# Rescheduling of the Vector and Pool engines' steady-state tile body: LN2 statistics, weight-check pieces and the last low parts of the hidden operands

A Trainium2 kernel in raw Bass, reviewed for correctness before it was run.

## The reference

~~~python
import numpy as np
import jax
import jax.numpy as jnp
def _softmax(x, axis=-1):
    return jax.nn.softmax(x, axis=axis)
def _gelu(x):
    return jax.nn.gelu(x, approximate=True)
def _silu(x):
    return jax.nn.silu(x)
def _sigmoid(x):
    return jax.nn.sigmoid(x)
def _layernorm(x, axis=-1, eps=1e-05):
    m = jnp.mean(x, axis=axis, keepdims=True)
    v = jnp.var(x, axis=axis, keepdims=True)
    return (x - m) / jnp.sqrt(v + eps)
def _scatter_add(tgt, idx, src, axis=0):
    return tgt.at[idx].add(src)
def _segment_sum(src, seg, n):
    return jax.ops.segment_sum(src, seg, n)
kernel_name = 'mk_prb_d1_jaxref_r4_f3f054'
def setup_inputs(seed: int=0):
    np.random.seed(seed)
    _w = jnp.asarray
    def _L0_attn_setup():
        import jax, jax.numpy as jnp
        import numpy as np
        LN_EPS = 1e-05
        def _phi(x):
            return jax.nn.elu(x) + 1.0
        key = jax.random.key(seed)
        ks = jax.random.split(key, 5)
        B, N, D = (4, 2048, 256)
        s = 1.0 / np.sqrt(D)
        return {'H': jax.random.normal(ks[0], (B, N, D), dtype=jnp.float32), 'W_qkv': jax.random.normal(ks[1], (3 * D, D), dtype=jnp.float32) * s, 'b_qkv': jax.random.normal(ks[2], (3 * D,), dtype=jnp.float32) * 0.01, 'W_proj': jax.random.normal(ks[3], (D, D), dtype=jnp.float32) * s, 'b_proj': jax.random.normal(ks[4], (D,), dtype=jnp.float32) * 0.01, 'gamma': jnp.ones((D,), dtype=jnp.float32), 'beta': jnp.zeros((D,), dtype=jnp.float32)}
    _L0_attn_in = _L0_attn_setup()
    def _L0_ffn_setup():
        import jax, jax.numpy as jnp
        import numpy as np
        D_IN, D_HID = (256, 1024)
        def _ternary(key, shape):
            return jax.random.randint(key, shape, -1, 2).astype(jnp.float32)
        def _tlin(x, w, s):
            return jnp.einsum('bsi,oi->bso', x, w) * s
        key = jax.random.key(seed)
        ks = jax.random.split(key, 12)
        inv = lambda fan: 1.0 / np.sqrt(fan).astype(np.float32)
        return {'x': jax.random.normal(ks[0], (4, 512, D_IN), dtype=jnp.float32), 'w1_w': _ternary(ks[1], (D_HID, D_IN)), 'w1_s': jax.random.uniform(ks[2], (D_HID,), dtype=jnp.float32) * inv(D_IN), 'w2_w': _ternary(ks[3], (D_HID, D_IN)), 'w2_s': jax.random.uniform(ks[4], (D_HID,), dtype=jnp.float32) * inv(D_IN), 'h1_w': _ternary(ks[5], (D_HID, D_HID)), 'h1_s': jax.random.uniform(ks[6], (D_HID,), dtype=jnp.float32) * inv(D_HID), 'h2_w': _ternary(ks[7], (D_HID, D_HID)), 'h2_s': jax.random.uniform(ks[8], (D_HID,), dtype=jnp.float32) * inv(D_HID), 'w3_w': _ternary(ks[9], (D_IN, D_HID)), 'w3_s': jax.random.uniform(ks[10], (D_IN,), dtype=jnp.float32) * inv(D_HID)}
    _L0_ffn_in = _L0_ffn_setup()
    _d = {'L0_attn_H': _L0_attn_in['H'], 'L0_attn_W_qkv': _L0_attn_in['W_qkv'], 'L0_attn_b_qkv': _L0_attn_in['b_qkv'], 'L0_attn_W_proj': _L0_attn_in['W_proj'], 'L0_attn_b_proj': _L0_attn_in['b_proj'], 'L0_attn_gamma': _L0_attn_in['gamma'], 'L0_attn_beta': _L0_attn_in['beta'], 'L0_ffn_w1_w': _L0_ffn_in['w1_w'], 'L0_ffn_w1_s': _L0_ffn_in['w1_s'], 'L0_ffn_w2_w': _L0_ffn_in['w2_w'], 'L0_ffn_w2_s': _L0_ffn_in['w2_s'], 'L0_ffn_h1_w': _L0_ffn_in['h1_w'], 'L0_ffn_h1_s': _L0_ffn_in['h1_s'], 'L0_ffn_h2_w': _L0_ffn_in['h2_w'], 'L0_ffn_h2_s': _L0_ffn_in['h2_s'], 'L0_ffn_w3_w': _L0_ffn_in['w3_w'], 'L0_ffn_w3_s': _L0_ffn_in['w3_s']}
    _x0 = _d['L0_attn_H']
    _d['L0_attn_H'] = jax.random.normal(jax.random.fold_in(jax.random.key(seed), 1), (16, 512, 256), dtype=_x0.dtype)
    del _x0
    return _d
def reference(L0_attn_H, L0_attn_W_qkv, L0_attn_b_qkv, L0_attn_W_proj, L0_attn_b_proj, L0_attn_gamma, L0_attn_beta, L0_ffn_w1_w, L0_ffn_w1_s, L0_ffn_w2_w, L0_ffn_w2_s, L0_ffn_h1_w, L0_ffn_h1_s, L0_ffn_h2_w, L0_ffn_h2_s, L0_ffn_w3_w, L0_ffn_w3_s):
    def _L0_attn_ref(H, W_qkv, b_qkv, W_proj, b_proj, gamma, beta):
        import jax, jax.numpy as jnp
        import numpy as np
        LN_EPS = 1e-05
        def _phi(x):
            return jax.nn.elu(x) + 1.0
        B, N, D = H.shape
        num_heads = 16
        head_dim = D // num_heads
        residual = H
        qkv = jnp.einsum('bnd,ed->bne', H, W_qkv) + b_qkv
        qkv = qkv.reshape(B, N, 3, num_heads, head_dim).transpose(2, 0, 3, 1, 4)
        q, k, v = (qkv[0], qkv[1], qkv[2])
        q = _phi(q)
        k = _phi(k)
        kv = jnp.einsum('bhnd,bhnv->bhdv', k, v)
        k1 = k.sum(axis=2)
        qkv_out = jnp.einsum('bhnd,bhdv->bhnv', q, kv)
        qk1 = jnp.sum(q * k1[:, :, None, :], axis=-1, keepdims=True)
        out = qkv_out / jnp.clip(qk1, 1e-06, None)
        out = out.reshape(B, N, D)
        out = jnp.einsum('bnd,ed->bne', out, W_proj) + b_proj
        mu = out.mean(axis=-1, keepdims=True)
        var = out.var(axis=-1, keepdims=True)
        out = (out - mu) * jax.lax.rsqrt(var + LN_EPS) * gamma + beta
        return out + residual
    def _L0_ffn_ref(x, w1_w, w1_s, w2_w, w2_s, h1_w, h1_s, h2_w, h2_s, w3_w, w3_s):
        import jax, jax.numpy as jnp
        import numpy as np
        D_IN, D_HID = (256, 1024)
        def _ternary(key, shape):
            return jax.random.randint(key, shape, -1, 2).astype(jnp.float32)
        def _tlin(x, w, s):
            return jnp.einsum('bsi,oi->bso', x, w) * s
        h = jax.nn.silu(_tlin(x, w1_w, w1_s)) * _tlin(x, w2_w, w2_s)
        h = jax.nn.gelu(_tlin(h, h1_w, h1_s), approximate=False)
        h = jax.nn.gelu(_tlin(h, h2_w, h2_s), approximate=False)
        return _tlin(h, w3_w, w3_s)
    x = L0_attn_H
    xn = _layernorm(x, axis=-1)
    x = x + _L0_attn_ref(xn, L0_attn_W_qkv, L0_attn_b_qkv, L0_attn_W_proj, L0_attn_b_proj, L0_attn_gamma, L0_attn_beta) + _L0_ffn_ref(xn, L0_ffn_w1_w, L0_ffn_w1_s, L0_ffn_w2_w, L0_ffn_w2_s, L0_ffn_h1_w, L0_ffn_h1_s, L0_ffn_h2_w, L0_ffn_h2_s, L0_ffn_w3_w, L0_ffn_w3_s)
    return x
_drawn_inputs = setup_inputs
def setup_inputs(seed=0):
    import zlib
    import numpy as np
    out = dict(_drawn_inputs(seed))
    spreads = {'L0_attn_gamma': (1.0, 0.2), 'L0_attn_beta': (0.0, 0.1)}
    factors = {}
    for name, (base, spread) in spreads.items():
        noise = np.random.default_rng([zlib.crc32(name.encode()), seed]).standard_normal(out[name].shape)
        drawn = base * np.exp(spread * noise) if base else spread * noise
        out[name] = jnp.asarray(drawn.astype(out[name].dtype))
    for name, factor in factors.items():
        out[name] = (out[name] * factor).astype(out[name].dtype)
    return out
~~~

## The kernel before

This version passed the check below.

Parts that the change does not touch are left out, as marked.

~~~python
import concourse.bass as bass
from concourse import mybir
F32 = mybir.dt.float32
F32R = mybir.dt.float32r
U32 = mybir.dt.uint32
I32 = mybir.dt.int32
F16 = mybir.dt.float16
BF16 = mybir.dt.bfloat16
ALU = mybir.AluOpType
ACT = mybir.ActivationFunctionType
AX_X = mybir.AxisListType.X
P = 128
B, N, D = 16, 512, 256
HID = 1024
HEADS = 16
TC = N // P
DC = D // P
HC = HID // P
EPS = 1e-5
LIFT = 4096.0
F_HID = 2 * DC * HID
F_OUT = F_HID + 2 * HC * HID
W_GATE = 0
W_UP = W_GATE + DC * HID
W_OUT = W_UP + DC * HID
HK = HC // 2
HT = N // 2
BLOCK_COLS = HK * 2 * P
SETS = 4
A11, A12, A21, A22 = range(4)
PRODUCTS = 7
X_OF = {1: "B11", 2: "B21", 3: "B22", 4: "T4", 5: "T1", 6: "T2", 7: "T3"}
RAW_OF = {1: A11, 2: A12, 4: A22}
ORDER = (1, 5, 6, 7, 2, 3, 4)
PAIRED = tuple((s, i) for p in range(2) for i in ORDER for s in (2 * p, 2 * p + 1))
RING_PARTS = ((0, 1), (1, 2), (3, 2), (5, 2))
SUM_FOR = (5, 7, 6, 3)
READ_BY_SUM = {A22: 1, A21: 2, A11: 3, A12: 4}
SUM_READ_BY = {0: 3, 2: 4}
PLAIN = ((A11, "B11", "C11"), (A11, "B12", "C12"), (A21, "B11", "C21"), (A21, "B12", "C22"),
         (A12, "B21", "C11"), (A12, "B22", "C12"), (A22, "B21", "C21"), (A22, "B22", "C22"))
PLAIN_BLOCKS = (A11, A21, A12, A22)
PLAIN_BANK = ({"C11": 4, "C12": 5, "C21": 0, "C22": 1}, {"C11": 2, "C12": 3, "C21": 4, "C22": 5},
              {"C11": 0, "C12": 1, "C21": 2, "C22": 3}, {"C11": 4, "C12": 5, "C21": 1, "C22": 2})
PLAIN_PLACE = ({A11: 0, A21: 1, A12: 2, A22: 3}, {A11: 4, A21: 5, A12: 6, A22: 0},
               {A11: 1, A21: 2, A12: 3, A22: 4}, {A11: 5, A21: 6, A12: 1, A22: 2})
PLAIN_READ = ({}, {A22: (0, 1)}, {A11: (0, 3), A21: (0, 5), A12: (0, 7), A22: (1, 1)},
              {A11: (1, 3), A21: (1, 5), A12: (2, 1), A22: (2, 3)})
PLAIN_FREE = ((1, 7), (3, 7), (2, 7), (3, 3))
PLAIN_G = {"B11": 0, "B12": 2, "B21": 3, "B22": 4}
PLAIN_H = {"B11": 1, "B12": 5, "B21": 6, "B22": 0}
PLAIN_HI = ("G0B11", "G0B12", "G0B2", "G1B11", "G1B12", "G1B2", "H0B11", "H0B12", "H0B21", "H0B22", "H1B11", "H1B12",
            "H1B21", "H1B22", "O0C11", "O0C12", "O0C21", "O0C22", "O1C11", "O1C12", "O1C21", "O1C22")
PLAIN_LO = ("G0B11", "G0B12", "G1B11", "G1B12", "G0B21", "G1B21", "G0B22", "G1B22", "H0B11", "H0B12", "H0B21",
            "H0B22", "H1B11", "H1B12", "H1B21", "H1B22", "O0C11", "O0C12", "O0C21", "O0C22", "O1C11", "O1C12",
            "O1C21", "O1C22")
PLAIN_GELU = ("0C11", "0C12", "0C21", "0C22", "1C11", "1C12", "1C21", "1C22", "2C11", "2C12", "2C21", "2C22",
              "3C11", "3C12", "3C21", "3C22")
BANKS = ((4, 2, 0), (5, 3, 1)) * 2
ADDS = tuple(f"{2 * p + s}{c}" for p in range(2) for c in ("u", "w", "C22", "C12", "C21") for s in range(2))
GELUS = ("0C22", "0C11", "1C11", "1C22", "0C12", "1C12", "0C21", "1C21",
         "2C22", "3C22", "2C11", "3C11", "2C12", "3C12", "2C21", "3C21")
OUT_BANKS = (4, 0)
SLOTS = 7
A_SLOT = {"B11": 0, "T1": 1, "T3": 2, "B21": 3, "B22": 4, "T2": 5, "T4": 6}
H_SLOT = {"B11": 0, "T2": 1, "T3": 2, "B22": 3, "B21": 4, "T1": 5, "T4": 6}
VALUE_AT = {"B11": "T1", "B12": "T3", "T1": "T2", "T2": "T4", "T3": "T3", "T4": "T4", "B21": "B21", "B22": "B22"}
BLOCK_OF = {"C11": "B11", "C12": "B12", "C21": "B21", "C22": "B22"}
O_SLOT = {"C11": 0, "C12": 1, "C21": 2, "C22": 3}
V_GATE, V_UP, V_HID1, V_HID2, V_BQ = 0, HC, 2 * HC, 3 * HC, 4 * HC
V_COLS = 4 * HC + DC
R_OUT, R_GAMMA, R_BETA, R_BPROJ, R_BKV = 0, D, 2 * D, 3 * D, 4 * D
R_COLS = 6 * D
WARM_UP = 5
TURNS = B - 2
ALL_BLOCKS = SETS * (PRODUCTS + 1) * BLOCK_COLS
BLOCKS_PER_TURN, GATE_PER_TURN, OUT_PER_TURN = ALL_BLOCKS // TURNS, F_HID // TURNS, HC * D // TURNS
CHECKS = 6
CHECK_COLS = -(-(BLOCKS_PER_TURN + GATE_PER_TURN + OUT_PER_TURN) // CHECKS)
LAST_BLOCKS = BLOCKS_PER_TURN - (CHECKS - 1) * CHECK_COLS
assert 0 < LAST_BLOCKS and LAST_BLOCKS + GATE_PER_TURN + OUT_PER_TURN <= CHECK_COLS
REST = ((ALL_BLOCKS - TURNS * BLOCKS_PER_TURN, TURNS * BLOCKS_PER_TURN),
        (F_HID - TURNS * GATE_PER_TURN, TURNS * GATE_PER_TURN),
        (HC * D - TURNS * OUT_PER_TURN, F_OUT + TURNS * OUT_PER_TURN))
assert 0 < min(n for n, _ in REST) and sum(n for n, _ in REST) <= CHECK_COLS
GATE_ORDER = (0, 4, 1, 5, 2, 6, 3, 7)
GATE_PAIRS = 3
LO_FIRST_GROUPS = (1, 3, 6)
HI_FIRST, LO_FIRST = (0, 1), (1, 0)
(A_T0, A_T1,
 A_Q0, A_Q1,
 A_C0, A_C1, A_C2, A_C3,
 A_KV0, A_KV1,
 A_S0, A_S1, A_S2, A_S3,
 A_R0, A_R1,
 A_P0, A_P1) = range(18)
A_STEPS = A_P1 + 1
HH = HEADS // DC
VW = P + 2
KW = P + HH
HI = ("G0B11", "G0T1", "G0B2", "G0T2", "G0T4", "G1B11", "G0T3", "G1T1", "G1T2", "G1B2", "G1T3", "G1T4",
      "H0B22", "H0B11", "H1B11", "H1B22", "H0T1", "H1T1", "H0T2", "H1T2", "H0T3", "H1T3", "H0B21", "H1B21", "H0T4", "H1T4",
      "O0C22", "O1C22", "O0C11", "O1C11", "O0C12", "O1C12", "O0C21", "O1C21")
LO = ("G0B11", "G0T1", "G0T2", "G1B11", "G1T1", "G0T3", "G1T2", "G1T3", "G0B21", "G1B21", "G0B22", "G1B22", "G0T4", "G1T4",
      "H0B11", "H1B11", "H0T1", "H1T1", "H0T2", "H1T2", "H0B22", "H1B22", "H0T3", "H1T3", "H0T4", "H1T4", "H0B21", "H1B21",
      "O0C22", "O1C22", "O0C11", "O1C11", "O0C12", "O1C12", "O0C21", "O1C21")
DVE_T = ("G0T1", "G0T2", "G0T3", "G0T4", "G1T1", "G1T2", "G1T3", "G1T4", "H0T1", "H1T1", "H0T2", "H1T2", "H0T3", "H1T3", "H0T4", "H1T4")
class Count:
    def __init__(self, sem, per, credit=0, unit=1):
        self.sem, self.per, self.credit, self.unit = sem, per, credit, unit
    def at(self, t, n):
        return t * (self.per * self.unit) + (self.credit + n + 1) * self.unit
class Named(Count):
    def __init__(self, sem, names, first=1):
        super().__init__(sem, len(names), -first * len(names))
        self.names = names
    def after(self, t, name):
        return self.sem, self.at(t, self.names.index(name))
def block_kernel(nc, H, w_ffn, w_attn, vecs, rows, consts, out):
    x_dram = H.rearrange("b (c p) d -> b p c d", c=TC)
    qkv_dram = w_attn[:, 0:DC * 3 * D].rearrange("p (k o) -> p k o", k=DC)
    out_halves = out.rearrange("b (h c p) d -> (b h) p c d", h=2, p=P)
    blocks_dram = nc.dram_tensor("weight_blocks", (P, SETS * (PRODUCTS + 1) * BLOCK_COLS), F32, kind="Internal").ap()
    top = [-(-nc.sbuf_base // 64) * 64]
    def sb(name, shape, dtype=F32, at=None):
        size = 4
        for n in shape[1:]:
            size *= n
        if dtype in (F16, BF16):
            size //= 2
        if at is None:
            at = top[0]
            top[0] += -(-size // 32) * 32
        return nc.alloc_sbuf_tensor_at(name, shape, dtype, offset=at)
    w_at = top[0]
    w = sb("w_ffn", [P, W_OUT], F32R)
    w_full = sb("w_ffn_full", [P, W_OUT], at=w_at)
    ring_at = top[0]
    ring = sb("hidden_weights", [P, PRODUCTS, HK, 2 * P], F32R)
    ring_full = sb("hidden_weights_full", [P, PRODUCTS, HK, 2 * P], at=ring_at)
    wqkv = sb("wqkv_parts", [P, 2, DC, 3 * D], F32R)
    wproj = sb("wproj_parts", [P, 2, 2, D], F32R)
    rowv = sb("row_vectors", [P, R_COLS])
    vec = sb("vectors", [P, V_COLS])
    const = sb("constants", [P, 2 * P + HEADS // DC])
    ones = sb("ones", [P, 1])
    xnT_at = top[0]
    xnT = sb("xnT", [P, DC, 2, N], F32R)
    warm = sb("warm_up_zeros", [P, N], at=xnT_at)
    pair_bytes = 2 * SLOTS * 2 * HT * 4
    o_bytes = 2 * 4 * 2 * HT * 4
    ha_at = top[0]
    ha = sb("operands_a", [P, HK, SLOTS, 2, HT], F32R)
    ha_values = sb("values_a", [P, HK, SLOTS, 2, HT], at=ha_at)
    ha_short = sb("lo_a_in_16_bits", [P, HK, SLOTS, 2, 2 * HT], F16, at=ha_at)
    top[0] = max(top[0], ha_at + pair_bytes + 2 * o_bytes)
    hg = [sb(f"hidden_out_{p}", [P, 2, 4, 2, HT], F32R, at=ha_at + pair_bytes + p * o_bytes) for p in range(2)]
    hg_short = [sb(f"lo_out_in_16_bits_{p}", [P, 2, 4, 2, 2 * HT], F16, at=ha_at + pair_bytes + p * o_bytes) for p in range(2)]
    hg_values = [sb(f"values_out_{p}", [P, 2, 4, 2, HT], at=ha_at + pair_bytes + p * o_bytes) for p in range(2)]
    hb_at = top[0]
# ... lines 161 to 203 left out
    ps = nc.alloc_psum_tensor("ps", [P, 8, N], F32)
# ... lines 205 to 217 left out
    def operands(group):
        buf, pair, slot = {"G0": (ha, 0, A_SLOT), "G1": (ha, 1, A_SLOT),
                           "H0": (hb, 0, H_SLOT), "H1": (ha, 0, H_SLOT)}[group]
        return buf[:, 2 * pair:2 * pair + 2], slot
    def values(group):
        buf, pair, slot = {"G0": (ha_values, 0, A_SLOT), "G1": (ha_values, 1, A_SLOT),
                           "H0": (hb_values, 0, H_SLOT), "H1": (ha_values, 0, H_SLOT)}[group]
        return buf[:, 2 * pair:2 * pair + 2], slot
    def hi_part(group, block):
# ... lines 227 to 231 left out
    def short_lo_part(group, block):
        buf, pair, slot = {"G0": (ha_short, 0, A_SLOT), "G1": (ha_short, 1, A_SLOT),
                           "H0": (hb_short, 0, H_SLOT), "H1": (ha_short, 0, H_SLOT)}[group]
        return buf[:, 2 * pair:2 * pair + 2, slot[block], 1, 0:HT]
    def high_halves(weights):
# ... lines 237 to 240 left out
    def sem(name):
        return nc.alloc_semaphore(name)
# ... lines 243 to 332 left out
    ln1_var = Count(sem("ln1_var_and_mean"), 2, -2)
    ln2_var = Count(sem("ln2_var_and_mean"), 2)
    ln2_stat = Count(sem("ln2_statistics"), 2 * TC)
    ln2_norm = Count(sem("ln2_normalised"), TC)
    ln2_step = Count(sem("ln2_gain_shift_sum"), 3)
    ln1_root = Count(sem("ln1_rstd_and_shift"), 3, -3)
    ln2_root = Count(sem("ln2_rstd_and_shift"), 2)
    def bank_read(t, step):
        count, n = {A_T0: (xnT_split, 0), A_T1: (xnT_split, 1), A_Q0: (q_read, 0), A_Q1: (q_read, 1),
# ... lines 342 to 362 left out
    def plain_operand(group, block):
        buf, full, short, pair = {"G0": (ha, ha_values, ha_short, 0), "G1": (ha, ha_values, ha_short, 1),
                                  "H0": (hb, hb_values, hb_short, 0), "H1": (ha, ha_values, ha_short, 0)}[group]
        slot = (PLAIN_G if group[0] == "G" else PLAIN_H)[block]
        two = slice(2 * pair, 2 * pair + 2)
        value_slot = A_SLOT["T1"] if group[0] == "G" and block == "B11" else slot
        return buf[:, two, slot, 0, :], short[:, two, slot, 1, 0:HT], full[:, two, value_slot, 1, :]
    def hi_made(t, group, block):
        name = "B2" if group[0] == "G" and block in ("B21", "B22") else block
        return hi.after(t, group + name)
    def lo_made(t, group, block):
# ... lines 374 to 376 left out
    def value_made(t, group, block):
        which = int(group[1])
        if group[0] == "G":
            o = 2 * which + 1 + (HK if block in ("B21", "B22") else 0)
            return h_made.sem, h_made.at(t, GATE_ORDER.index(o))
        return gelu.after(t, f"{which}C{block[1:]}")
    def lo_place_free(t, group, block):
        return {"T1": lo_made(t, group, "B11"), "T2": lo_made(t, group, "T1"),
                "B21": difference_made(t, group, "T4"), "B22": difference_made(t, group, "T3")}[block]
    def halves(tmp, c):
        return tmp[:, c * D:(c + 1) * D].rearrange("p (h n) -> p h n", h=DC)
# ... lines 388 to 431 left out
    with block:
        @block.sync
        def _(sp):
# ... lines 435 to 521 left out
            def body_of(first):
                checking = first == 0
                def body(t, more):
                    if checking and more:
                        load_piece(t - 1, 0)
                    elif checking:
                        load_rest()
                    else:
                        refill_all(t, 0)
                    if more:
                        load_x(t + 1, first)
                    if checking and more:
                        load_piece(t - 1, 1)
                        load_piece(t - 1, 2)
                        load_piece(t - 1, 3)
                        load_piece(t - 1, 4)
                        load_piece(t - 1, 5)
                    if not checking:
                        refill_all(t, 1)
                        refill_all(t, 2)
                        if more:
                            refill_all(t, 3)
                    store_out(t, first, checking and not more)
                return body
            def prologue(t):
# ... lines 547 to 566 left out
        def _(pool):
# ... lines 568 to 572 left out
            pool.wait_ge(s_ones_row, 1)
            def inverse_root(t, which, var, root):
                pool.wait_ge(var.sem, var.at(t, 1))
                tt(rstd[which][:], vare[which][:], power[:], ALU.pow).then_inc(root.sem, 1)
                pool.wait_ge(root.sem, root.at(t, 0))
                tt(shift[which][:], mean_neg[which][:], rstd[which][:], ALU.mult).then_inc(root.sem, 1)
            def ln1(t):
                inverse_root(t, 0, ln1_var, ln1_root)
                tt(rstd_and_one[:], rstd[0][:], ones_row[:], ALU.add).then_inc(ln1_root.sem, 1)
            def refill(t, turn, g):
                pool.wait_ge(*ring_part_free(t, turn, g))
                if g == 0 and turn % 2 == 1:
                    pair = (turn + 1) % SETS // 2
                    pool.wait_ge(s_copied[2 * pair], 64)
                    pool.wait_ge(s_copied[2 * pair + 1], 64)
                pool.sem_inc(refill_begun.sem, 1)
                pool.dma_start(of_ring(ring, g), part_weights((turn + 1) % SETS, g)).then_inc(ring_loaded[g].sem, 16)
            def first_block(set_, b):
                if b in PLAIN_READ[set_]:
                    of_set, old = next((i, o) for i in range(set_ - 1, -1, -1) for o in PLAIN_BLOCKS
                                       if PLAIN_PLACE[i][o] == PLAIN_PLACE[set_][b])
                    pool.wait_ge(s_sums[of_set], READ_BY_SUM[old])
                    step, n = PLAIN_READ[set_][b]
                    pool.wait_ge(*plain_prod.after(0, f"{step}{n}"))
                pool.dma_start(ring[:, PLAIN_PLACE[set_][b]], hidden_block(set_, b)).then_inc(s_first[set_][b], 16)
            def second_tile(g):
                step, n = PLAIN_FREE[g]
                pool.wait_ge(*plain_prod.after(0, f"{step}{n}"))
                pool.wait_ge(s_sums[SETS - 1], 4)
                for at in range(4):
                    pool.wait_ge(s_stored[0][at], 16)
                pool.wait_ge(s_copied[0], 64)
                pool.wait_ge(s_copied[1], 64)
                pool.dma_start(of_ring(ring, g), part_weights(0, g)).then_inc(ring_loaded[g].sem, 16)
            def first_body():
                for b in PLAIN_BLOCKS:
                    first_block(1, b)
                first_block(2, A11)
                first_block(2, A21)
                first_block(2, A12)
                first_block(2, A22)
                first_block(3, A11)
                first_block(3, A21)
                ln1(1)
                inverse_root(0, 1, ln2_var, ln2_root)
                first_block(3, A12)
                first_block(3, A22)
                for n in range(4):
                    pool.wait_ge(s_stored[SETS - 1][n], 16)
                pool.wait_ge(s_sums[SETS - 1], 4)
                pool.dma_start(w_out[:], w_ffn[:, F_OUT:]).then_inc(s_w_out, 16)
                for g in (0, 2, 3, 1):
                    second_tile(g)
            def body_of(first):
                def body(t, more):
                    filling = first == 0
                    if filling:
                        refill(t, 0, 0)
                        refill(t, 0, 1)
                        refill(t, 0, 2)
                        refill(t, 0, 3)
                        refill(t, 1, 0)
                        refill(t, 1, 1)
                    if more:
                        ln1(t + 1)
                    if filling:
                        refill(t, 1, 2)
                        refill(t, 1, 3)
                        refill(t, 2, 0)
                    inverse_root(t, 1, ln2_var, ln2_root)
                    if filling:
                        refill(t, 2, 1)
                        refill(t, 2, 2)
                        refill(t, 2, 3)
                    if first == 0 and more:
                        refill(t, 3, 0)
                        refill(t, 3, 1)
                        refill(t, 3, 2)
                        refill(t, 3, 3)
                return body
            def prologue(t):
                for half in range(2):
                    two = slice(2 * half, 2 * half + 2)
                    pool.wait_ge(s_first_var, half + 1)
                    tt(rstd[0][:, two], vare[0][:, two], power[:, two], ALU.pow).then_inc(s_first_rstd, 1)
                pool.wait_ge(s_q_raw, 16)
                pool.dma_start(w[:], w_ffn[:, 0:F_HID]).then_inc(s_w_gate, 16)
                for b in PLAIN_BLOCKS:
                    first_block(0, b)
            over_tiles(pool, 0, prologue, body_of(0), first_body)
            second_pass_if_needed(pool, lambda: over_tiles(pool, B, ln1, body_of(B)))
        @block.tensor
        def _(pe):
            pe.wait_ge(s_zeros, 1)
            for i in range(WARM_UP):
                nc.tensor.matmul(att_bank(A_P0), warm[:, 0:P], warm[:], start=True, stop=True).then_inc(s_warm, 1)
            mm = nc.tensor.matmul
            def three(bank, wh, wl, xh, xl, first, last):
                mm(bank, wl, xh, start=first, stop=False)
                mm(bank, wh, xl, start=False, stop=False)
                return mm(bank, wh, xh, start=False, stop=last)
            def first_transposes():
                for n, k in enumerate((0, 1, 2, 3)):
                    if k < 2:
                        pe.wait_ge(xn_made.sem, xn_made.at(0, k + 2))
                    else:
                        pe.wait_ge(s_xn_half, k - 1)
                    for c in range(DC):
                        r = nc.tensor.transpose(att_bank(A_T0 + c)[:, k * P:(k + 1) * P], xn[:, k, c * P:(c + 1) * P], ident)
                        if n == TC - 1:
                            r.then_inc(att_ready.sem, 1)
            def transposes(t, c):
                if c == 0:
                    pe.wait_ge(xn_made.sem, xn_made.at(t, TC - 1))
                pe.wait_ge(*bank_read(t - 1, A_P0 + c))
                bank = att_bank(A_T0 + c)
                for k in range(TC):
                    r = nc.tensor.transpose(bank[:, k * P:(k + 1) * P], xn[:, k, c * P:(c + 1) * P], ident)
                r.then_inc(att_ready.sem, 1)
            def q_step(t, c):
                pe.wait_ge(*bank_read(t, A_T0 + c))
                bank = att_bank(A_Q0 + c)
                cols = slice(c * P, (c + 1) * P)
                for k in range(DC):
                    if c == 0:
                        pe.wait_ge(xnT_split.sem, xnT_split.at(t, k))
# ... lines 699 to 747 left out
            def run(first, full):
# ... lines 749 to 772 left out
                def quarter_product(t, s, i, g, part, begins=False, ends=False):
                    block_of_b = X_OF[i]
                    group = (("G0", "G1") if s < 2 else ("H0", "H1"))[g]
                    firsts = (1, 6, 5)
                    lasts = (2, 4, 3)
# ... lines 778 to 806 left out
                def plain_product(s, n):
# ... lines 808 to 811 left out
                    pe.wait_ge(s_first[s][a], 16)
                    groups = ("G0", "G1") if s < 2 else ("H0", "H1")
                    order = LO_FIRST if s % 2 == 1 and n % 2 == 0 else HI_FIRST
                    for part in order:
# ... lines 816 to 1022 left out
        def _(act):
# ... lines 1024 to 1056 left out
            def ln2_normalise(t):
                act.wait_ge(ln2_root.sem, ln2_root.at(t, 1))
                for c in range(TC):
                    nc.scalar.activation(pn[:, c, :], pn[:, c, :], ACT.Identity, scale=rstd[1][:, c:c + 1],
# ... lines 1061 to 1065 left out
            def hi_of_lower(t, group):
                act.wait_ge(*value_made(t, group, "B22"))
                buf, slot = operands(group)
                two = slice(slot["B21"], slot["B22"] + 1)
                nc.scalar.activation(buf[:, :, two, 0, :], values(group)[0][:, :, two, 1, :],
                                     ACT.Copy, scale=LIFT).then_inc(hi.sem, 1)
# ... lines 1072 to 1135 left out
            def plain_hi_of_lower(group):
                pair = int(group[1])
                act.wait_ge(h_made.sem, h_made.at(0, GATE_ORDER.index(2 * pair + 1 + HK)))
                two = slice(PLAIN_G["B21"], PLAIN_G["B22"] + 1)
                nc.scalar.activation(ha[:, 2 * pair:2 * pair + 2, two, 0, :], ha_values[:, 2 * pair:2 * pair + 2, two, 1, :],
                                     ACT.Copy, scale=LIFT).then_inc(plain_hi.sem, 1)
# ... lines 1142 to 1158 left out
            def first_body():
# ... lines 1160 to 1176 left out
                for c in ("C11", "C12", "C21", "C22"):
                    plain_gelu_of(0, c)
                    plain_hi_of("H0", BLOCK_OF[c])
                for c in ("C11", "C12", "C21", "C22"):
                    plain_gelu_of(1, c)
                    plain_hi_of("H1", BLOCK_OF[c])
                ln1_apply(1)
                ln2_normalise(0)
# ... lines 1185 to 1196 left out
            def body(t, more):
# ... lines 1198 to 1222 left out
                gelu_of(t, 0, "C22")
                hi_of_block(t, "H0", "B22")
                gelu_of(t, 0, "C11")
                gelu_of(t, 1, "C11")
                gelu_of(t, 1, "C22")
                hi_of_block(t, "H0", "B11")
                hi_of_block(t, "H1", "B11")
                hi_of_block(t, "H1", "B22")
                gelu_of(t, 0, "C12")
                gelu_of(t, 1, "C12")
                hi_of_difference(t, "H0", "T1")
                hi_of_difference(t, "H1", "T1")
                gelu_of(t, 0, "C21")
                gelu_of(t, 1, "C21")
                hi_of_difference(t, "H0", "T2")
                hi_of_difference(t, "H1", "T2")
                keep_first(t, 2)
                keep_first(t, 3)
                hi_of_difference(t, "H0", "T3")
                hi_of_difference(t, "H1", "T3")
                if more:
                    act.wait_ge(att_ready.sem, att_ready.at(t, A_P1))
                    ln1_apply(t + 1)
                hi_of_block(t, "H0", "B21")
                hi_of_block(t, "H1", "B21")
                hi_of_difference(t, "H0", "T4")
                hi_of_difference(t, "H1", "T4")
                if more:
                    transposed_hi(t + 1, 0)
# ... lines 1252 to 1279 left out
        def _(dve):
# ... lines 1281 to 1373 left out
            def gated(t, o):
                n = GATE_ORDER.index(o)
                dve.wait_ge(silu_made.sem, silu_made.at(t, n))
                if isinstance(t, int) and t == 0 and n == 0:
                    dve.wait_ge(s_lowered, 1)
                first = A_SLOT[VALUE_AT["B11"]] if o < HK else A_SLOT[VALUE_AT["B21"]]
                two = lambda ap: ap.rearrange("p (h n) -> p h n", h=2)
                v.scalar_tensor_tensor(out=ha_values[:, o % HK, first:first + 2, 1, :], in0=two(gate_bank(o, 1)),
                                       scalar=vec[:, V_UP + o:V_UP + o + 1], in1=two(gate[:, n % 2, :]),
                                       op0=ALU.mult, op1=ALU.mult).then_inc(h_made.sem, 1)
            def lo(t, group, block, full):
                dve.wait_ge(*hi_made(t, group, block))
                if block in ("T1", "T2", "B21", "B22"):
                    dve.wait_ge(*lo_place_free(t, group, block))
                part = lo_part(group, block) if full else short_lo_part(group, block)
# ... lines 1389 to 1413 left out
            def t2(t, group):
                if group == "H1":
                    dve.wait_ge(*prod.after(t, "1P4"))
                if group[0] == "G":
# ... lines 1418 to 1423 left out
            def t4(t, group):
                dve.wait_ge(*value_made(t, group, "B21"))
                dve.wait_ge(*lo_made(t, group, "T2"))
                difference(t, group, "T4", "B21", "T2")
            def sum_into(t, s, i, dst, kept):
                dve.wait_ge(*prod.after(t, f"{s}P{i}"))
# ... lines 1430 to 1444 left out
            def add_c21(t, s):
                sum_into(t, s, 4, 0, 0)
            def ln2_stats(t):
                for half in range(2):
                    dve.wait_ge(att_ready.sem, att_ready.at(t, A_P0 + half))
# ... lines 1450 to 1452 left out
                for c in range(TC):
                    if c % 2 == 0:
                        dve.wait_ge(o_made.sem, o_made.at(t, c // 2))
                    v.bn_stats(bn[:, c, :], pn[:, c, :]).then_inc(ln2_stat.sem, 1)
                aggregate(t, 1, ln2_stat, ln2_var)
            def ln2_gain_and_shift(t):
                row = lambda r: rowv[:, r:r + D].unsqueeze(1).to_broadcast([P, TC, D])
# ... lines 1460 to 1496 left out
            def clear_low():
# ... lines 1498 to 1500 left out
                dve.wait_ge(s_low0, 1)
            def check_piece(turn, j):
                dve.wait_ge(piece_checked.sem, piece_checked.at(turn, j - 1))
                dve.wait_ge(piece_loaded[j].sem, piece_loaded[j].at(turn, 0))
# ... lines 1505 to 1573 left out
            def run(first):
                checking = first == 0
                def prologue(t):
                    if checking:
                        first_ln1_stats()
                        first_shift(0)
# ... lines 1580 to 1586 left out
                    transposed_lo(t, 1)
                    if checking:
                        split_kv_weights()
                        lower_scales()
# ... lines 1591 to 1593 left out
                    put_ones(t)
                    if checking:
                        dve.wait_ge(s_bias_kv, 16)
                    z_step(t, 0)
# ... lines 1598 to 1604 left out
                def first_body():
# ... lines 1606 to 1626 left out
                    swap(0, 1)
                    plain_lo_of("G0", "B21")
                    plain_lo_of("G1", "B21")
                    plain_lo_of("G0", "B22")
                    plain_lo_of("G1", "B22")
# ... lines 1632 to 1640 left out
                    sum_of_weights(1, 3)
                    plain_lo_of("H0", "B11")
                    plain_lo_of("H0", "B12")
                    plain_lo_of("H0", "B21")
                    plain_lo_of("H0", "B22")
                    ln2_stats(0)
                    ln1_stats(1)
                    plain_lo_of("H1", "B11")
                    plain_lo_of("H1", "B12")
                    sum_of_weights(2, 0)
                    sum_of_weights(2, 1)
                    plain_lo_of("H1", "B21")
                    plain_lo_of("H1", "B22")
                    sum_of_weights(2, 2)
                    sum_of_weights(2, 3)
# ... lines 1656 to 1678 left out
                    z_step(1, 2)
                    z_step(1, 3)
                    phi_k(1, 0)
                    phi_k(1, 1)
                    phi_k(1, 2)
                    phi_k(1, 3)
                    output(0, 1)
                    clear_low()
                def body(t, more):
                    gated(t, 0)
                    gated(t, 4)
                    cut_kv(t, 0)
                    gated(t, 1)
                    cut_kv(t, 1)
                    t1(t, "G0")
                    lo(t, "G0", "B11", first > 0)
                    gated(t, 5)
                    lo(t, "G0", "T1", first > 0)
                    t2(t, "G0")
                    normalise(t, 0)
                    gated(t, 2)
                    t3(t, "G0")
                    lo(t, "G0", "T2", first > 0)
                    gated(t, 6)
                    t4(t, "G0")
                    swap(t, 0)
                    gated(t, 3)
                    t1(t, "G1")
                    lo(t, "G1", "B11", first > 0)
                    gated(t, 7)
                    lo(t, "G1", "T1", first > 0)
                    t2(t, "G1")
                    normalise(t, 1)
                    lo(t, "G0", "T3", first > 0)
                    lo(t, "G1", "T2", first > 0)
                    swap(t, 1)
                    t3(t, "G1")
                    t4(t, "G1")
                    lo(t, "G1", "T3", first > 0)
                    lo(t, "G0", "B21", first > 0)
                    lo(t, "G1", "B21", first > 0)
                    add_u(t, 0)
                    add_u(t, 1)
                    rows_lo(t, 0)
                    rows_lo(t, 1)
                    lo(t, "G0", "B22", first > 0)
                    lo(t, "G1", "B22", first > 0)
                    add_w(t, 0)
                    add_w(t, 1)
                    add_c22(t, 0)
                    add_c22(t, 1)
                    lo(t, "G0", "T4", first > 0)
                    lo(t, "G1", "T4", first > 0)
                    if more:
                        ln1_stats(t + 1)
                    lo(t, "H0", "B11", first > 0)
                    lo(t, "H1", "B11", first > 0)
                    if checking and more:
                        check_piece(t - 1, 0)
                    add_c12(t, 0)
                    add_c12(t, 1)
                    t1(t, "H0")
                    t1(t, "H1")
                    t2(t, "H0")
                    add_c21(t, 0)
                    add_c21(t, 1)
                    t2(t, "H1")
                    lo(t, "H0", "T1", first > 0)
                    lo(t, "H1", "T1", first > 0)
                    lo(t, "H0", "T2", first > 0)
                    lo(t, "H1", "T2", first > 0)
                    t3(t, "H0")
                    t3(t, "H1")
                    lo(t, "H0", "B22", first > 0)
                    lo(t, "H1", "B22", first > 0)
                    ln2_stats(t)
                    lo(t, "H0", "T3", first > 0)
                    lo(t, "H1", "T3", first > 0)
                    add_u(t, 2)
                    add_u(t, 3)
                    t4(t, "H0")
                    t4(t, "H1")
                    if checking and more:
                        check_piece(t - 1, 1)
                    lo(t, "H0", "T4", first > 0)
                    lo(t, "H1", "T4", first > 0)
                    lo(t, "H0", "B21", first > 0)
                    lo(t, "H1", "B21", first > 0)
                    if more:
                        transposed_lo(t + 1, 0)
                    if checking and more:
                        check_piece(t - 1, 2)
                    if more:
                        transposed_lo(t + 1, 1)
                    add_w(t, 2)
                    add_w(t, 3)
                    add_c22(t, 2)
                    add_c22(t, 3)
                    if more:
                        cut_lo(t + 1)
                    if checking and not more:
                        check_rest()
                    if checking and more:
                        check_piece(t - 1, 3)
                    if not more:
                        ln2_gain_and_shift(t)
                        ln2_sum(t)
                    lo_of_output(t, 0, "C22", first > 0)
                    lo_of_output(t, 1, "C22", first > 0)
                    add_c12(t, 2)
                    add_c12(t, 3)
                    lo_of_output(t, 0, "C11", first > 0)
                    lo_of_output(t, 1, "C11", first > 0)
                    lo_of_output(t, 0, "C12", first > 0)
                    lo_of_output(t, 1, "C12", first > 0)
                    add_c21(t, 2)
                    add_c21(t, 3)
                    if checking and more:
                        check_piece(t - 1, 4)
                    if more:
                        put_ones(t + 1)
                    lo_of_output(t, 0, "C21", first > 0)
                    lo_of_output(t, 1, "C21", first > 0)
                    if more:
                        ln2_gain_and_shift(t)
                        ln2_sum(t)
                        z_step(t + 1, 0)
                        output(t, 0)
                        z_step(t + 1, 1)
                        phi_q(t + 1, 0)
                        phi_q(t + 1, 1)
                        z_step(t + 1, 2)
                        z_step(t + 1, 3)
                        phi_k(t + 1, 0)
                        if checking:
                                check_piece(t - 1, 5)
                        phi_k(t + 1, 1)
                        phi_k(t + 1, 2)
                        phi_k(t + 1, 3)
                    else:
                        if checking:
                            dve.wait_ge(s_flag_sum, 1)
                            v.tensor_copy(flag[:], att_bank(A_T0)[0:1, 0:1]).then_inc(s_flag, 1)
                        output(t, 0)
                    if more:
                        output(t, 1)
                    else:
                        last_output(t, first // B)
# ... lines 1827 to 1832 left out
def kernel(**inputs):
# ... lines 1834 to 1863 left out
    args = [nc.dram_tensor(k, v.shape, _mybir.dt.from_np(v.dtype), kind="ExternalInput").ap() for k, v in arrays.items()]
    args.append(nc.dram_tensor("out_0_dram", (B, N, D), _mybir.dt.float32, kind="ExternalOutput").ap())
# ... lines 1866 to 1869 left out
~~~

## The change

The change reorders work in the per-tile body so that the second layer norm's statistics are taken soon after the attention projection is ready, and Pool computes their inverse root before the later weight refills. The weight-check pieces move to earlier points in the Vector stream, where there should be slack. The low parts of `B21` for the second hidden layer are made before those of `T4`, and the `LO` name table follows the new order.

~~~diff
--- before.py
+++ after.py
@@ -101,9 +101,9 @@
 HI = ("G0B11", "G0T1", "G0B2", "G0T2", "G0T4", "G1B11", "G0T3", "G1T1", "G1T2", "G1B2", "G1T3", "G1T4",
       "H0B22", "H0B11", "H1B11", "H1B22", "H0T1", "H1T1", "H0T2", "H1T2", "H0T3", "H1T3", "H0B21", "H1B21", "H0T4", "H1T4",
       "O0C22", "O1C22", "O0C11", "O1C11", "O0C12", "O1C12", "O0C21", "O1C21")
 LO = ("G0B11", "G0T1", "G0T2", "G1B11", "G1T1", "G0T3", "G1T2", "G1T3", "G0B21", "G1B21", "G0B22", "G1B22", "G0T4", "G1T4",
-      "H0B11", "H1B11", "H0T1", "H1T1", "H0T2", "H1T2", "H0B22", "H1B22", "H0T3", "H1T3", "H0T4", "H1T4", "H0B21", "H1B21",
+      "H0B11", "H1B11", "H0T1", "H1T1", "H0T2", "H1T2", "H0B22", "H1B22", "H0T3", "H1T3", "H0B21", "H1B21", "H0T4", "H1T4",
       "O0C22", "O1C22", "O0C11", "O1C11", "O0C12", "O1C12", "O0C21", "O1C21")
 DVE_T = ("G0T1", "G0T2", "G0T3", "G0T4", "G1T1", "G1T2", "G1T3", "G1T4", "H0T1", "H1T1", "H0T2", "H1T2", "H0T3", "H1T3", "H0T4", "H1T4")
 class Count:
     def __init__(self, sem, per, credit=0, unit=1):
@@ -634,14 +634,13 @@
                         refill(t, 1, 0)
                         refill(t, 1, 1)
                     if more:
                         ln1(t + 1)
+                    inverse_root(t, 1, ln2_var, ln2_root)
                     if filling:
                         refill(t, 1, 2)
                         refill(t, 1, 3)
                         refill(t, 2, 0)
-                    inverse_root(t, 1, ln2_var, ln2_root)
-                    if filling:
                         refill(t, 2, 1)
                         refill(t, 2, 2)
                         refill(t, 2, 3)
                     if first == 0 and more:
@@ -1730,12 +1729,13 @@
                     lo(t, "G0", "T4", first > 0)
                     lo(t, "G1", "T4", first > 0)
                     if more:
                         ln1_stats(t + 1)
+                    ln2_stats(t)
                     lo(t, "H0", "B11", first > 0)
                     lo(t, "H1", "B11", first > 0)
                     if checking and more:
-                        check_piece(t - 1, 0)
+                        check_piece(t - 1, 1)
                     add_c12(t, 0)
                     add_c12(t, 1)
                     t1(t, "H0")
                     t1(t, "H1")
@@ -1750,26 +1750,22 @@
                     t3(t, "H0")
                     t3(t, "H1")
                     lo(t, "H0", "B22", first > 0)
                     lo(t, "H1", "B22", first > 0)
-                    ln2_stats(t)
+                    if checking and more:
+                        check_piece(t - 1, 2)
                     lo(t, "H0", "T3", first > 0)
                     lo(t, "H1", "T3", first > 0)
                     add_u(t, 2)
                     add_u(t, 3)
                     t4(t, "H0")
                     t4(t, "H1")
-                    if checking and more:
-                        check_piece(t - 1, 1)
+                    lo(t, "H0", "B21", first > 0)
+                    lo(t, "H1", "B21", first > 0)
                     lo(t, "H0", "T4", first > 0)
                     lo(t, "H1", "T4", first > 0)
-                    lo(t, "H0", "B21", first > 0)
-                    lo(t, "H1", "B21", first > 0)
                     if more:
                         transposed_lo(t + 1, 0)
-                    if checking and more:
-                        check_piece(t - 1, 2)
-                    if more:
                         transposed_lo(t + 1, 1)
                     add_w(t, 2)
                     add_w(t, 3)
                     add_c22(t, 2)
~~~

## The check

The check is the build for the chip, then a run in the instruction-level simulator with its race detector on. The run must end, and the outputs must be finite and agree with the reference within bounds. The ways it can end:

A. it passes
B. a data race: two accesses to the same memory (SBUF, PSUM or DRAM) that nothing orders, a PSUM bank conflict among them
C. a semaphore race: a wait that different increments can meet, or an increment or clear that is not ordered with a wait and can change what the wait sees
D. deadlock or hang: instructions wait on each other for ever, whether the build finds the cycle, the simulator stops, or the run times out
E. NaN or inf turns up in an output or on the way
F. wrong values: finite, but they differ from the reference by more than the check allows
G. a read of memory that was never written or still holds another tile's data, or an access out of bounds
H. the build refuses the kernel: no space, an operand or instruction that the hardware rules do not allow, or a check of the builder such as low-precision accumulation
I. the chip stops the program with an error

## The review, before the run

**Weight-check pieces (Vector), the largest risk.** The old `body` calls `check_piece(t - 1, j)` for j = 0, 1, 2, 3, 4, 5, once each. The places are after `lo H1 B11`, after `t4 H1`, between the two `transposed_lo` calls, and then three later ones.

In the new body the call after `lo H1 B11` reads `check_piece(t - 1, 1)`, and `check_piece(t - 1, 2)` stands after `lo H1 B22`. The old calls for 1 and 2 are deleted, and 3, 4 and 5 are untouched. Hunk offsets leave no room for another edit: the second hunk nets −1, and the third starts at 1730 → 1729. No call with j = 0 remains.

The first line of the function is `dve.wait_ge(piece_checked.sem, piece_checked.at(turn, j - 1))`. `Count.at` gives `turn * per * unit + (credit + n + 1) * unit`. On tile t = 1, turn = 0:
- The old first call, j = 0, waited for `at(0, -1)` = `credit * unit`, the state before any piece.
- The new first call, j = 1, waits for `at(0, 0)`, one unit more. That unit belongs to piece 0's check.

The increment itself is in omitted lines. Whether Vector's compare or a consumer of its result posts it, it follows from a piece-0 check that is never issued. Vector therefore stalls on its own stream at the first check of tile 1.

SP still issues `load_piece(t - 1, 0)`, so piece 0 is loaded and nobody consumes it. Nothing on SP can supply the missing count. PE, ACT and Pool then run dry: the next Vector work includes `add_c12`, `t1(t, "H0")` and all later low parts.

Even without the stall, piece 0's weights would go unchecked in each of the 14 turns.

**LN2 statistics moved up.** `ln2_stats(t)` waits on `att_ready.at(t, A_P0 + half)` and now precedes `lo(t, "H0", "B11", ...)`. This is safe only if PE issues the projection before any product that needs H's low parts. PE's order is not shown, so this is a second, smaller chance of a cycle.

`bn` may be shared with `ln1_stats(t + 1)`, which now runs just before. `first_body` already runs `ln2_stats(0)` and `ln1_stats(1)` back to back, so that adjacency is accepted in the opposite order. Index 0 and index 1 of `rstd`, `vare` and `mean_neg` are separate. An earlier write of `pn` could lose an ordering against the previous tile's readers. Vector's own `output(t - 1, 1)` is earlier in its stream.

**Pool.** `inverse_root(t, 1, ...)` now precedes `refill(t, 1, 2)`. It waits for `ln2_var`, which Vector now posts before the stalled call. Merging the two `if filling:` blocks keeps the refill order, so the `refill_begun` and `ring_loaded` counts are unchanged. A cycle would need PE to want ring part 2 before `A_P1`; the visible code does not settle this.

**LO order.** The table now has `H0B21, H1B21, H0T4, H1T4`, and the body issues exactly that. `lo_place_free` for `B21` needs `difference_made(t, group, "T4")`, and both `t4` calls come before it. ACT makes the B21 high parts before T4, which agrees. `Named.after` users follow the table. Safe.

**`transposed_lo` merge.** Both calls remain under `if more:` in the same order. Safe.

**Shapes, dtypes, space, numerics.** No operand, allocation or instruction form changes. `first_body` is untouched, so tile 0 runs as before.

The place that deserves the least trust is the run of `check_piece` calls in `body`: five calls against a six-step count, the first waiting for the missing step.

A 2%, B 2%, C 1%, D 92%, E 0.5%, F 1%, G 0.5%, H 0.5%, I 0.5%

Forecast: D

## The result

The version deadlocked.

~~~text
DeadlockException: Deadlock detected!
simulate(): machine quiescent with 7 timeline(s) still parked — deadlock:
  core 0 I-2409: parked on SemWait { wait: SyncWait { sync_type: semaphore, id: 212, ant_name: Some("products_added"), wait_mode: sem_ge_reg, wait_value: None, wait_reg: Some("PE_tmp_2406") }, receive_overhead_ns: 12 }
  core 0 I-6001: parked on SemWait { wait: SyncWait { sync_type: semaphore, id: 212, ant_name: Some("products_added"), wait_mode: sem_ge_reg, wait_value: None, wait_reg: Some("Activation_tmp_5998") }, receive_overhead_ns: 8 }
  core 0 I-6002: parked on DeviceAcquire { device: Engine { engine: Activation, component: WAIT_STAGE }, role: OTHER, parts: DeviceParts { mask: 65535, mode: 0 } }
  core 0 I-6004: parked on DeviceAcquire { device: Engine { engine: Activation, component: WAIT_STAGE }, role: OTHER, parts: DeviceParts { mask: 65535, mode: 0 } }
  core 0 I-714: parked on SemWait { wait: SyncWait { sync_type: semaphore, id: 202, ant_name: Some("product_ready"), wait_mode: sem_ge_reg, wait_value: None, wait_reg: Some("Pool_tmp_711") }, receive_overhead_ns: 8 }
  core 0 I-9098: parked on SemWait { wait: SyncWait { sync_type: semaphore, id: 185, ant_name: Some("raw_piece_checked"), wait_mode: sem_ge_reg, wait_value: None, wait_reg: Some("SP_tmp_226") }, receive_overhead_ns: 0 }
  core 0 I-9177: parked on SemWait { wait: SyncWait { sync_type: semaphore, id: 185, ant_name: Some("raw_piece_checked"), wait_mode: sem_ge_reg, wait_value: None, wait_reg: Some("DVE_tmp_7551") }, receive_overhead_ns: 11 }
  Core 0: DVE waits for an instruction of its own.
  The program has branches, so an instruction said to be still to come may never run.
  Core 0: DVE is stuck at I-9177 (FusedRegOps, just before kernel.py:1504): raw_piece_checked (Sem185) is 1 and must be >= 2. DVE I-7559 (TensorScalarPtr, kernel.py:1504) would add 1, but comes 1 instruction after this wait, on the same engine; 5 more instructions would add to it.
  Core 0: PE is stuck at I-2409 (EventSemaphore, just before kernel.py:795): products_added (Sem212) is 6 and must be >= 7. DVE I-7436 (TensorTensor, kernel.py:1429) adds 1 on each pass of its loop, and DVE is stuck in that loop at I-9177; 79 more instructions would add to it.
  Core 0: SP is stuck at I-9098 (FusedRegOps, just before kernel.py:451): raw_piece_checked (Sem185) is 1 and must be >= 2. DVE I-7559 (TensorScalarPtr, kernel.py:1504) would add 1, but comes 1 instruction after I-9177, where DVE is stuck; 5 more instructions would add to it.
[cut]
~~~

## The repair

A later version passed the same check. Against the failing version:

~~~diff
--- before.py
+++ after.py
@@ -1707,18 +1707,20 @@
                     gated(t, 7)
                     lo(t, "G1", "T1", first > 0)
                     t2(t, "G1")
                     normalise(t, 1)
                     lo(t, "G0", "T3", first > 0)
                     lo(t, "G1", "T2", first > 0)
                     swap(t, 1)
                     t3(t, "G1")
                     t4(t, "G1")
+                    if checking and more:
+                        check_piece(t - 1, 0)
                     lo(t, "G1", "T3", first > 0)
                     lo(t, "G0", "B21", first > 0)
                     lo(t, "G1", "B21", first > 0)
                     add_u(t, 0)
                     add_u(t, 1)
                     rows_lo(t, 0)
                     rows_lo(t, 1)
                     lo(t, "G0", "B22", first > 0)
                     lo(t, "G1", "B22", first > 0)
~~~

## Why

**The fault.** The change takes one step out of a counted chain. In the old `body`, Vector calls `check_piece(t - 1, j)` for j = 0 to 5. The diff turns `check_piece(t - 1, 0)` into `check_piece(t - 1, 1)`, adds `check_piece(t - 1, 2)` after the `lo` calls of `B22`, and deletes the old calls for 1 and 2. It adds no call with j = 0.

**The wait.** `check_piece` begins with `dve.wait_ge(piece_checked.sem, piece_checked.at(turn, j - 1))`. Since `at` returns `t * (self.per * self.unit) + (self.credit + n + 1) * self.unit`, j = 0 asks for `credit * unit` on turn 0, and j = 1 asks for one `unit` more. In the old order the check of piece 0 adds that unit before the wait for it.

The tool reports `raw_piece_checked (Sem185) is 1 and must be >= 2`. These numbers fit a credit of 1 and a unit of 1, though the line that builds `piece_checked` is left out.

**Which trip.** `products_added` stands at 6. Before the stuck check, one trip of `body` issues six sums: `add_u`, `add_w` and `add_c22`, each for 0 and 1. `ADDS` has twenty names per tile, so if this semaphore counts them, a later trip would show a larger number. The stall is then on the first trip, t = 1, turn 0.

**The order on Vector.** In code order, `lo(t, "H1", "B11", ...)` comes first, then the waiter, which is the first line of `check_piece(t - 1, 1)`. That call's own increment follows it, and `add_c12(t, 0)` comes later still.

The tool says the same: I-7559 `would add 1, but comes 1 instruction after this wait, on the same engine`, and `DVE waits for an instruction of its own.` The remaining increments are stranded as well.

**The other engines.**
- PE needs `products_added` at 7. The seventh sum in `body` is `add_c12(t, 0)`, behind Vector's wait.
- An Activation instruction is parked on `products_added` too, with two more held at the engine's wait stage.
- SP waits for the same `raw_piece_checked >= 2`. In its body, `load_piece(t - 1, 1)` follows `load_piece(t - 1, 0)`, and line 451 may be the wait in that second load or in a later one.
- Pool is parked on `product_ready`, presumably for products PE has not reached.

**The repair.** Its two lines are all of it: `if checking and more:` and `check_piece(t - 1, 0)`, placed after `t4(t, "G1")`. In code order this stands ahead of `check_piece(t - 1, 1)`. It asks for the count before any piece of the turn, which the standing 1 meets under the credit above. SP issues `load_piece(t - 1, 0)` first in its body, so the data for the call is on its way.

The call then posts the missing increment. This is a cure: the wait is unchanged, and piece 0 is really checked again, where the failing version would have skipped it.

**What is unrelated.** The repair leaves every other edit in place: the earlier `ln2_stats(t)`, Pool's earlier `inverse_root`, the `B21`/`T4` order with its `LO` entries, and the merged `transposed_lo` calls. That version passed, so none of these causes the deadlock.

**Not settled.** The evidence does not show where the standing 1 comes from, what `per` is, or which source line Pool's wait belongs to.

## On a chip

The fault would hang a chip too, because Vector waits in its own instruction stream for an increment that comes only after the wait, and no other engine is shown adding it. The Trainium skill's "Debugging Trainium Hangs" names unsatisfiable semaphore waits as a cause of kernel hangs, and says an execute that outlives its time limit is reported as `NRT_TIMEOUT` or status 1204. No chip run is shown.

## The review in hindsight

The review was right, and the deciding step was listing the calls by their j before and after the change: "No call with j = 0 remains." It backed this with the hunk offsets, which show no added or removed line between the hunks, and then put j = 0 and j = 1 through `Count.at` to find the one missing unit. It also named tile 1, which the six sums counted in `products_added` support.

It left open whether Vector itself posts the increment. The run shows that it does, one instruction after the wait.

One small gap remains. It said of piece 0 that it "is loaded and nobody consumes it", but did not say that SP would park on the same count; the run shows SP waiting for `raw_piece_checked >= 2`.

Its second suspicion, a cycle through the earlier `ln2_stats(t)`, did not come about. Vector passed that call before it stuck, and the repaired version keeps it there and passes.

## What to carry to other kernels

When numbered steps of a counted chain are moved within an engine's stream, list the step numbers in code order before and after, and confirm that each appears once and in ascending order. A step that waits for the count of the step before it hangs when an earlier number is missing and nothing else adds to the count. Put the first step after a gap through the threshold formula and find the increment that should meet it: if that increment comes only later in the same stream, the engine waits for itself, and engines that need its later work park behind it.
